# Top-2 MoE, causal forget-gate attention, and top-2 MoE again

A Trainium2 kernel in raw Bass, and a series of changes to it. Each change is traced through the code, then its result is given.

The kernel runs a mixture-of-experts layer, an attention layer with 16 heads, and a second mixture-of-experts layer over one SBUF-resident `x_all`. Each engine has its own program: `run_layers` issues `moe1`, attention and `moe2` as software-pipelined steps cut into parts, and `beside` interleaves parts where two layers overlap. PE writes PSUM banks, ACT copies and exponentiates, DVE does reductions and elementwise work, GpSimd does set-up and some adds, and SP moves data through DRAM. Cross-engine dependences, and many same-engine ones, are ordered by semaphore counts, most of them compared with a value computed from the step index. Attention scores are computed once as queries by keys to get row maxima, and once turned, with the negated maxima as extra contraction rows, for the exponentials.

## The inputs

The reference program's inputs, by name, type and shape:

~~~text
L0_attn_x: float32 [16, 256, 128]
L0_attn_Wq: float32 [128, 128]
L0_attn_Wk: float32 [128, 128]
L0_attn_Wv: float32 [128, 128]
L0_attn_Wo: float32 [128, 128]
L0_attn_Wf: float32 [128, 16]
L0_ffn_Wg: float32 [128, 8]
L0_ffn_We: float32 [8, 128, 128]
L0_ffn_be: float32 [8, 128]
~~~

## The kernel

This version passes the check below. Parts that the changes do not touch are left out, as marked.

~~~python
import concourse.bass as bass
from concourse import mybir
from contextlib import ExitStack
FP32 = mybir.dt.float32
FP32R = mybir.dt.float32r
BF16 = mybir.dt.bfloat16
U32 = mybir.dt.uint32
ALU = mybir.AluOpType
ACT = mybir.ActivationFunctionType
AX = mybir.AxisListType
P = 128
EPS = 1e-5
BANK = 512
def at_least(eng, sem, value):
    if isinstance(value, int) and value <= 0:
        return
    eng.wait_ge(sem, value)
def wait_apart(eng, sem, value, counted):
    eng.wait_ge(sem, value)
    eng.sem_inc(counted, 1)
def run_steps(eng, step, first, last, body, unroll, after=None):
    lo, hi = body
    for i in range(first, lo):
        step(i, i)
        if after is not None:
            after(i)
    with eng.Fori(0, (hi - lo) // unroll) as k:
        for part in range(unroll):
            step(k * unroll + (lo + part), lo + part)
    for i in range(hi, last):
        step(i, i)
def run_layers(eng, moe1, attention, moe2, groups, seqs, after=None):
    def moe_steps(part, first, last, after=None):
        run_steps(eng, lambda i, s: [part(i, s, k) for k in range(4)], first, last, (2, groups - 2), 2, after)
    def beside(order, i_attention, moe, i_moe):
        for at, which in enumerate(order):
            done = order[:at].count(which)
            if which == "a":
                attention(i_attention, i_attention, done)
            else:
                moe(i_moe, i_moe, done)
    moe_steps(moe1, -2, groups - 2, after)
    beside("amamammaaa", -2, moe1, groups - 2)
    beside("amamammaaa", -1, moe1, groups - 1)
    run_steps(eng, lambda i, s: [attention(i, s, k) for k in range(6)], 0, seqs - 1, (2, 2 + (seqs - 4) // 3 * 3), 3)
    beside("amaamamaam", seqs - 1, moe2, -2)
    beside("amaamamaam", seqs, moe2, -1)
    beside("amaamamaam", seqs + 1, moe2, 0)
    moe_steps(moe2, 1, groups)
def constants(nc, ctx, w, c):
    sem = lambda name: ctx.enter_context(nc.semaphore(name))
    experts_in, small_in, bias_in = sem("experts_in"), sem("small_in"), sem("bias_in")
    filled, zeroed, split_hi, bias_hi = sem("filled"), sem("bias_zeroed"), sem("split_hi"), sem("bias_hi")
    pool_made, weights_split = sem("pool_made"), sem("weights_split")
    E, D = c["E"], P
    def load_weights(sp):
        sp.dma_start(c["we"][:, :, :], w["We"].rearrange("e h d -> h e d")).then_inc(experts_in, 16)
        sp.dma_start(c["wg"][:, :], w["Wg"]).then_inc(experts_in, 16)
    def load_rest(sp):
        sp.wait_ge(zeroed, 1)
        for part in range(3):
            for q in range(4):
                row = 32 * part + q * E
                sp.dma_start(c["bias"][row:row + E, q * D:(q + 1) * D], w["be"]).then_inc(bias_in, 16)
        for name in ("Wq", "Wk", "Wv", "Wo", "Wf"):
            sp.dma_start(c[name][:, :], w[name]).then_inc(small_in, 16)
    def make(pool):
        nc.gpsimd.memset(c["minus_half"][:, :], -0.5).then_inc(pool_made, 1)
        nc.gpsimd.memset(c["ident"][:, :], 0.0).then_inc(filled, 1)
        nc.gpsimd.memset(c["bias"][:, :], 0.0).then_inc(zeroed, 1)
        pool.wait_ge(filled, 1)
        nc.gpsimd.affine_select(out=c["ident"][:, :], in_=c["ident"][:, :], compare_op=ALU.not_equal, fill=1.0,
                                base=0, pattern=[[-1, P]], channel_multiplier=1).then_inc(filled, 1)
        nc.gpsimd.iota(c["expert_no"][:, :], pattern=[[1, E]], base=0, channel_multiplier=0,
                       allow_small_or_imprecise_dtypes=True).then_inc(pool_made, 1)
        pool.wait_ge(pool_made, 2)
    def split_high(act):
        nc.scalar.preload_act_table_set("natural_log_exp_and_others")
        act.wait_ge(experts_in, 16 * 2)
        nc.scalar.activation(c["we_hi"][:, :], c["we"][:, :, :].rearrange("p e d -> p (e d)"), ACT.Copy).then_inc(split_hi, 1)
        nc.scalar.activation(c["wg_hi"][:, :], c["wg"][:, :], ACT.Copy).then_inc(split_hi, 1)
    def split_low(dve):
        dve.wait_ge(split_hi, 2)
        nc.vector.tensor_tensor(c["wg_lo"][:, :], c["wg"][:, :], c["wg_hi"][:, :].bitcast(FP32), ALU.subtract)
        nc.vector.tensor_tensor(c["we_lo"][:, :], c["we"][:, :, :].rearrange("p e d -> p (e d)"),
                                c["we_hi"][:, :].bitcast(FP32), ALU.subtract).then_inc(weights_split, 1)
        dve.wait_ge(pool_made, 2)
    def split_bias(dve):
        dve.wait_ge(bias_in, 16 * 12)
        nc.vector.tensor_copy(c["bias_split"][:, :], c["bias"][:, :]).then_inc(bias_hi, 1)
        dve.wait_ge(bias_hi, 1)
        nc.vector.tensor_tensor(c["bias_split"][64:96, :], c["bias"][64:96, :],
                                c["bias_split"][64:96, :].bitcast(FP32), ALU.subtract).then_inc(bias_hi, 1)
    return dict(load_weights=load_weights, load_rest=load_rest, make=make, split_high=split_high,
                split_low=split_low, split_bias=split_bias, filled=filled, small_in=small_in,
                weights_split=weights_split, bias_hi=bias_hi)
def moe_tiles(nc, ctx, E, Q, D):
    sb = lambda name, shape, dt: ctx.enter_context(nc.sbuf_tensor("m_" + name, shape, dt))
    stats = sb("stats", [P, Q, 6], FP32)
    moments = sb("moments", [P, 2, Q, 2], FP32)
    var_eps = sb("var_eps", [P, 2, Q], FP32)
    rstd = sb("rstd", [P, 2, Q], FP32)
    neg_mean = sb("neg_mean", [P, 2, Q], FP32)
    shift = sb("shift", [P, 2, Q], FP32)
    xn = sb("xn", [P, Q, D], FP32)
    xt_hi = sb("xt_hi", [P, 2, Q * P], FP32R)
    xt_lo = sb("xt_lo", [P, 2, Q * P], FP32R)
    best = sb("best", [P, Q, 8], FP32)
    best_no = sb("best_no", [P, Q, 8], U32)
    gap = sb("gap", [P, Q], FP32)
    egap = sb("egap", [P, Q], FP32)
    denom = sb("denom", [P, Q], FP32)
    g12 = sb("g12", [P, 2, Q], FP32)
    hot = sb("hot", [P, 2, Q, E], FP32)
    gates = sb("gates", [P, 2, Q, E], FP32)
    gates3 = sb("gates3", [P, 3, Q * E], FP32R)
    gates_t = sb("gates_t", [3 * Q * E, P], FP32R)
    scaled = sb("scaled", [P, 2, 4, D], FP32)
    pair = sb("pair", [P, 2, 2, D], FP32)
    upper = sb("upper", [P, 2, D], FP32)
    lower = sb("lower", [P, 2, 4, D], FP32)
    return (stats, moments, var_eps, rstd, neg_mean, shift, xn, xt_hi, xt_lo,
            best, best_no, gap, egap, denom, g12, hot,
            gates, gates3, gates_t, scaled, pair, upper, lower)
def moe_layer(nc, ctx, c, made, tiles, banks, x_all, tag, x_dram=None, out_dram=None, before=None):
    E, Q, G = c["E"], 4, x_all.shape[1] // 4
    D = P
    sem = lambda name: ctx.enter_context(nc.semaphore(tag + name))
# ... lines 129 to 146 left out
    low_chain, pair_done, upper_done, upper_used = sem("low_chain"), sem("pair_done"), sem("upper_done"), sem("upper_used")
    stored, waited = sem("stored"), sem("waited")
    CH = 8
    def load_group(sp, g):
        at_least(sp, x_in, g * 16)
        sp.dma_start(x_all[:, bass.ds(g * Q, Q), :],
                     x_dram[bass.ds(g * (Q * P), Q * P), :].rearrange("(q p) d -> p q d", p=P)).then_inc(x_in, 16)
    def store(sp):
        with sp.Fori(0, G) as g:
            sp.wait_ge(upper_used, g * Q + Q)
            sp.dma_start(out_dram[bass.ds(g * (Q * P), Q * P), :].rearrange("(q p) d -> p q d", p=P),
                         x_all[:, bass.ds(g * Q, Q), :]).then_inc(stored, 16)
        sp.wait_ge(stored, 16 * G)
    def gpsimd(pool):
        def add_upper(i, q):
            t = i * Q + q
            pool.wait_ge(high_used, t + 1)
            nc.gpsimd.tensor_tensor(pair[:, q % 2], scaled[:, q % 2, 0:2], scaled[:, q % 2, 2:4],
                                    ALU.add).then_inc(pair_done, 1)
            pool.wait_ge(pair_done, t + 1)
            at_least(pool, upper_used, t - 1)
            nc.gpsimd.tensor_tensor(upper[:, q % 2], pair[:, q % 2, 0], pair[:, q % 2, 1],
                                    ALU.add).then_inc(upper_done, 1)
        def part(i, s, q):
            N, B, b, n = s + 2 < G, 0 <= s, s % 2, i + 3
            if B:
                add_upper(i, q)
            if q == 0 and N:
                pool.wait_ge(eps_done, n)
                nc.gpsimd.tensor_tensor(rstd[:, b], var_eps[:, b], c["minus_half"][:, 0:Q],
                                        ALU.pow).then_inc(rstd_done, 1)
                pool.wait_ge(rstd_done, n)
                nc.gpsimd.tensor_tensor(shift[:, b], neg_mean[:, b], rstd[:, b], ALU.mult).then_inc(shift_done, 1)
        return part
    def scalar(act):
        def experts(i, s, q):
            t = i * Q + q
            act.wait_ge(y_ready, t + 1)
            at_least(act, pair_done, t - 1)
            for j in range(4):
                last = nc.scalar.activation(scaled[:, q % 2, j], y_high[q % 2][:, j * D:(j + 1) * D], ACT.Copy,
                                            scale=gates[:, s % 2, q, 4 + j:5 + j])
            last.then_inc(high_used, 1)
        def part(i, s, q):
            b, n = s % 2, i + 3
            N, A, B = s + 2 < G, -1 <= s and s + 1 < G, 0 <= s
            if q == 0 and B:
                act.wait_ge(gates_t_ready, i + 1)
                nc.scalar.activation(gates_t[:, :], gates_t_view, ACT.Copy).then_inc(gates_t_copied, 1)
            if q == 3 and N:
                act.wait_ge(xt_ready, n)
                nc.scalar.activation(xt_hi[:, b], xt_bank[:, :], ACT.Copy).then_inc(hi_ready, 1)
            if B:
                experts(i, s, q)
            if q == 1 and A:
                act.wait_ge(chain, (i + 1) * CH + 2)
                nc.scalar.activation(egap[:, :], gap[:, :], ACT.Exp).then_inc(egap_ready, 1)
            if q == 1 and N:
                act.wait_ge(shift_done, n)
                for k in range(Q):
                    last = nc.scalar.activation(xn[:, k], x_all[:, bass.ds((i + 2) * Q + k, 1), :].rearrange("p a d -> p (a d)"),
                                                ACT.Identity, scale=rstd[:, b, k:k + 1], bias=shift[:, b, k:k + 1])
                last.then_inc(xn_done, 1)
        return part
    def vector(dve):
        tile = lambda t: x_all[:, bass.ds(t, 1), :].rearrange("p a d -> p (a d)")
        every = c["expert_no"][:, :].unsqueeze(1).unsqueeze(1).broadcast_to([P, 2, Q, E])
        def expert(i, s, q, j):
# ... lines 215 to 219 left out
            nc.vector.scalar_tensor_tensor(out=lower[:, q % 2, j], in0=y_low[q % 2][:, j * D:(j + 1) * D],
                                           scalar=gates[:, s % 2, q, j:j + 1],
                                           in1=tile(t) if j == 0 else lower[:, q % 2, j - 1],
                                           op0=ALU.mult, op1=ALU.add).then_inc(low_chain, 1)
        def finish(t, q):
            dve.wait_ge(upper_done, t + 1)
            dve.wait_ge(low_chain, t * 4 + 4)
            nc.vector.tensor_tensor(tile(t), lower[:, q % 2, 3], upper[:, q % 2], ALU.add).then_inc(upper_used, 1)
        def after_link(n, k):
            dve.wait_ge(chain, (n - 1) * CH + k)
        def part(i, s, q):
            N, A, B = s + 2 < G, -1 <= s and s + 1 < G, 0 <= s
            a, b, m, n = (s + 1) % 2, s % 2, i + 3, i + 2
            flat = gates[:, a].rearrange("p q e -> p (q e)")
            if q == 0 and N:
                if x_dram is not None:
                    dve.wait_ge(x_in, m * 16)
                else:
                    dve.wait_ge(before["x_done"], 2 * m)
                for k in range(Q):
                    last = nc.vector.bn_stats(stats[:, k], tile((i + 2) * Q + k))
                last.then_inc(stat_done, 1)
            if q == 0 and B:
                dve.wait_ge(bias_ready, i + 1)
                xg = x_all[:, bass.ds(i * Q, Q), :].rearrange("p q d -> p (q d)")
                nc.vector.tensor_tensor(xg, xg, bias_bank[:, :], ALU.add).then_inc(bias_added, 1)
            if q == 0 and N:
                wait_apart(dve, stat_done, m, waited)
                for k in range(Q):
                    last = nc.vector.bn_aggr(moments[:, b, k], stats[:, k])
                last.then_inc(mom_done, 1)
            if B:
                if q == 0:
                    dve.wait_ge(bias_added, i + 1)
                expert(i, s, q, 0)
            if q == 0 and N:
                dve.wait_ge(mom_done, m)
                nc.vector.tensor_scalar(neg_mean[:, b], moments[:, b, :, 0], -1.0, None, ALU.mult)
                nc.vector.tensor_scalar(var_eps[:, b], moments[:, b, :, 1], EPS, None, ALU.add).then_inc(eps_done, 1)
            if q == 1 and A:
                wait_apart(dve, logits_ready, n, waited)
                for k in range(Q):
                    last = nc.vector.max(best[:, k], logits[:, k])
                last.then_inc(chain, 1)
            if q == 2 and A:
# ... lines 265 to 267 left out
                dve.wait_ge(egap_ready, n)
                nc.vector.tensor_scalar(denom[:, :], egap[:, :], 2.0, 2.0, ALU.mult, ALU.add).then_inc(chain, 1)
            if q == 3 and A:
                after_link(n, 6)
                nc.vector.tensor_tensor(gates[:, a], hot[:, 0], hot[:, 1], ALU.add).then_inc(chain, 1)
            if B:
                expert(i, s, q, 1)
# ... lines 275 to 283 left out
            if q == 3 and A:
                after_link(n, 7)
                nc.vector.tensor_copy(gates3[:, 0:3:2], flat.unsqueeze(1).broadcast_to([P, 2, Q * E])).then_inc(chain, 1)
            if B:
                expert(i, s, q, 2)
# ... lines 289 to 301 left out
            if q == 2 and A:
                after_link(n, 5)
                nc.vector.tensor_tensor(hot[:, :, :, :], hot[:, :, :, :],
                                        g12[:, :, :].unsqueeze(3).broadcast_to([P, 2, Q, E]), ALU.mult).then_inc(chain, 1)
            if q == 3 and s == G - 1:
                finish(G * Q - 1, 1)
        return part
    def tensor(pe):
        def experts(i, s, q):
            t = i * Q + q
            b = s % 2
            at_least(pe, low_chain, (t - 1) * 4)
            at_least(pe, high_used, t - 1)
            hi, lo = xt_hi[:, b, q * P:(q + 1) * P], xt_lo[:, b, q * P:(q + 1) * P]
            H = 4 * D
            for k, (x_part, w_part) in enumerate(((hi, c["we_hi"]), (hi, c["we_lo"]), (lo, c["we_hi"]))):
                nc.tensor.matmul(y_low[q % 2][:, :], x_part, w_part[:, 0:H], start=k == 0, stop=k == 2)
                last = nc.tensor.matmul(y_high[q % 2][:, :], x_part, w_part[:, H:2 * H], start=k == 0, stop=k == 2)
            last.then_inc(y_ready, 1)
        def part(i, s, q):
            a, n = (s + 1) % 2, i + 2
            N, A, B = s + 2 < G, -1 <= s and s + 1 < G, 0 <= s
            if s == -1 and q == 0 and x_dram is not None:
                pe.wait_ge(made["weights_split"], 1)
            if s == -2 and q == 3 and x_dram is not None:
                pe.wait_ge(made["filled"], 2)
            if s == 0 and q == 0 and x_dram is None:
                pe.wait_ge(before["attn_done"], 4 * G - 1)
                pe.wait_ge(before["wt_exp"], 2 * G * 12)
            if B:
                experts(i, s, q)
            if q == 0 and B:
                pe.wait_ge(gates_ready, i + 1)
                nc.tensor.transpose(gates_t_view, gates3[:, :, :].rearrange("p k n -> p (k n)").bitcast(FP32),
                                    c["ident"][:, :]).then_inc(gates_t_ready, 1)
                pe.wait_ge(gates_t_copied, i + 1)
                if A:
                    pe.wait_ge(lo_ready, n)
                if s == 0 and x_dram is not None:
                    pe.wait_ge(made["bias_hi"], 2)
                nc.tensor.matmul(bias_bank[:, :], gates_t[:, :], c["bias_split"][:, :],
                                 start=True, stop=True).then_inc(bias_ready, 1)
            if q == 1 and A:
                pe.wait_ge(lo_ready, n)
                for k in range(Q):
                    hi, lo = xt_hi[:, a, k * P:(k + 1) * P], xt_lo[:, a, k * P:(k + 1) * P]
                    nc.tensor.matmul(logits[:, k], hi, c["wg_hi"][:, :], start=True, stop=False)
                    nc.tensor.matmul(logits[:, k], hi, c["wg_lo"][:, :], start=False, stop=False)
                    last = nc.tensor.matmul(logits[:, k], lo, c["wg_hi"][:, :], start=False, stop=True)
                last.then_inc(logits_ready, 1)
            if q == 3 and N:
                pe.wait_ge(xn_done, i + 3)
                if B:
                    pe.wait_ge(bias_added, i + 1)
                else:
                    at_least(pe, lo_ready, n)
                for k in range(Q):
                    last = nc.tensor.transpose(xt_bank[:, k * P:(k + 1) * P], xn[:, k], c["ident"][:, :])
                last.then_inc(xt_ready, 1)
        return part
    return dict(load_group=load_group, store=store, gpsimd=gpsimd, scalar=scalar, vector=vector, tensor=tensor,
                tiles_done=upper_used, high_used=high_used)
def attention_layer(nc, ctx, c, made, banks, x_all, S_LEN, before):
    H, D = c["H"], P
    NSEQ = x_all.shape[1] // 2
    HD = D // H
    NG, NU = 4, H // 4
    ROWS = 3 * HD + 2
    KR = NG * ROWS
    KM = KR + 2
    SCALE = float(HD) ** -0.5
    N = S_LEN
    sb = lambda name, shape, dt: ctx.enter_context(nc.sbuf_tensor("a_" + name, shape, dt))
    sem = lambda name: ctx.enter_context(nc.semaphore("a_" + name))
# ... lines 376 to 400 left out
    weights = [sb(f"weights{n}", [P, 8, P], FP32) for n in range(3)]
    out_t = sb("out_t", [P, 2, NU * P], FP32)
    recip = sb("recip", [P, 2, H], FP32)
    attn = sb("attn", [P, 2, H, HD], FP32)
    attn_t = sb("attn_t", [P, N], FP32)
    ident16 = sb("ident16", [P, P], BF16)
    mask16 = sb("mask16", [P, 4, P], BF16)
    mask16_t = sb("mask16_t", [P, 4, P], BF16)
    score_bank = banks[0:2]
    wt_bank = banks[2:4]
    out_bank = banks[4:6]
    side_bank = banks[6]
    proj_bank = banks[7]
# ... lines 414 to 418 left out
    f_ready, f_copied, neg_abs_done = sem("f_ready"), sem("f_copied"), sem("neg_abs_done")
    exp_done, log_done, log_sig_done = sem("exp_done"), sem("log_done"), sem("log_sig_done")
    c_done, c_hi_done, c_lo_done = sem("c_done"), sem("c_hi_done"), sem("c_lo_done")
    qk_ready, qk_hi_done, qk_lo_done = sem("qk_ready"), sem("qk_hi_done"), sem("qk_lo_done")
    v_ready, v_copied = sem("v_ready"), sem("v_copied")
    rows_in = sem("rows_in")
    scores_ready, max_done = sem("scores_ready"), sem("max_done")
    max_t_ready, max_hi_done, max_lo_done = sem("max_t_ready"), sem("max_hi_done"), sem("max_lo_done")
    max_in = [sem("max_in0"), sem("max_in1")]
    wt_ready, wt_exp, av_done = sem("wt_ready"), sem("wt_exp"), sem("av_done")
    out_copied, turned_ready = sem("out_copied"), sem("turned_ready")
    recip_done, attn_done = sem("recip_done"), sem("attn_done")
    attn_t_ready, attn_t_copied = sem("attn_t_ready"), sem("attn_t_copied")
    proj_ready, proj_added = sem("proj_ready"), sem("proj_added")
    dve_waited, sp_waited = sem("dve_waited"), sem("sp_waited")
    k_stored, q_stored, c_stored, w_ordered = sem("k_stored"), sem("q_stored"), sem("c_stored"), sem("w_ordered")
    LOADS = NG + 1
    raw = lambda tile: tile[(slice(None),) * len(tile.shape)].bitcast(FP32)
    q_dram = nc.dram_tensor("q_stage", (3, NG, 3 * HD, NU, N), FP32, kind="Internal").ap()
    k_dram = nc.dram_tensor("k_stage", (3, NG, ROWS, NU, N), FP32, kind="Internal").ap()
    def constant_rows(sp):
        sp.wait_ge(zeroed, 4)
        ones = ones_r[:, :].bitcast(FP32).rearrange("r (u n) -> r u n", u=NU)
        for b in range(3):
            for g in range(NG):
                sp.dma_start(raw(q_rows[b])[ROWS * g + 3 * HD:ROWS * (g + 1), NU * g:NU * (g + 1), :], ones).then_inc(ones_in, 16)
            sp.dma_start(raw(k_rows[b])[KR:KM, :, :], ones).then_inc(ones_in, 16)
    def sync(sp):
        def max_rows(i, s, t):
            for part, parts_done in enumerate((max_hi_done, max_lo_done)):
                sp.wait_ge(parts_done, i * 2 + t + 1)
                sp.dma_start(raw(q_rows[s % 3])[KR + part:KR + part + 1, :, t * P:(t + 1) * P],
                             raw(max_t[t])[:, part, :]).then_inc(max_in[t], 16)
        def step(i, s):
            if 0 <= s - 1 < NSEQ:
                max_rows(i - 1, s - 1, 1)
            if 0 <= s + 1 < NSEQ:
                b, n = (s + 1) % 3, i + 2
                if 0 <= s:
                    wait_apart(sp, scores_ready, i * 12 + 1, sp_waited)
                at_least(sp, wt_ready, (i - 1) * 12)
                sp.wait_ge(q_stored, n * 16 * 3)
# ... lines 461 to 464 left out
                sp.wait_ge(c_stored, n * 16 * 2)
                sp.dma_start(raw(k_rows[b])[0:KR, :, :], k_dram[b].rearrange("g r u n -> (g r) u n")).then_inc(rows_in, 16)
            if 0 <= s < NSEQ:
                max_rows(i, s, 0)
# ... lines 469 to 480 left out
        run_steps(sp, step, -2, NSEQ + 2, (2, 2 + (NSEQ - 4) // 3 * 3), 3)
    def set_up_rows(pool, b):
        nc.gpsimd.memset(q_rows[b][:, :, :].bitcast(U32), 0).then_inc(zeroed, 1)
    def set_up_columns(pool):
        for b in range(3):
            nc.gpsimd.memset(v_sb[b][:, :, :, HD + 1:], 0.0)
            nc.gpsimd.memset(v_sb[b][:, :, :, HD:HD + 1], 1.0)
    def set_up_masks(pool):
        nc.gpsimd.memset(ones_r[:, :].bitcast(FP32), 1.0).then_inc(zeroed, 1)
        nc.gpsimd.memset(ones_row[:, :], 1.0)
        nc.gpsimd.memset(zero_row[:, :], 0.0)
        nc.gpsimd.memset(ident16[:, :], 0.0)
        nc.gpsimd.memset(mask16_t[:, :, :], 0.0)
        nc.gpsimd.memset(mask16[:, :, :], 0.0).then_inc(set_up, 1)
        pool.wait_ge(set_up, 1)
        nc.gpsimd.affine_select(out=ident16[:, :], in_=ident16[:, :], compare_op=ALU.not_equal, fill=1.0,
                                base=0, pattern=[[-1, P]], channel_multiplier=1)
        nc.gpsimd.affine_select(out=mask16_t[:, :, :], in_=mask16_t[:, :, :], compare_op=ALU.is_ge, fill=-1e30,
                                base=0, pattern=[[0, 4], [1, P]], channel_multiplier=-1)
        nc.gpsimd.affine_select(out=mask16[:, :, :], in_=mask16[:, :, :], compare_op=ALU.is_ge, fill=-1e30,
                                base=0, pattern=[[0, 4], [-1, P]], channel_multiplier=1).then_inc(set_up, 1)
        pool.wait_ge(set_up, 2)
    def gpsimd(pool):
        def part(i, s, j):
            if j == 0 and 0 <= s + 2 < NSEQ:
                n = i + 3
                pool.wait_ge(eps_done, n)
                nc.gpsimd.tensor_tensor(rstd[:, :], var_eps[:, :], c["minus_half"][:, 0:2], ALU.pow).then_inc(rstd_done, 1)
            if j == 5 and 0 <= s + 2 < NSEQ:
                n = i + 3
                pool.wait_ge(c_done, n)
                at_least(pool, c_stored, (n - 1) * 16 * 2)
                nc.gpsimd.tensor_tensor(c_parts[:, 0], neg_c[:, :], zero_row[:, :], ALU.add).then_inc(c_hi_done, 1)
                pool.wait_ge(c_hi_done, n)
                nc.gpsimd.tensor_tensor(c_parts[:, 1], neg_c[:, :], c_parts[:, 0].bitcast(FP32), ALU.subtract).then_inc(c_lo_done, 1)
        return part
    def order_columns(act):
        act.wait_ge(made["small_in"], 16 * 5)
        for ordered, name in ((wq_gdu, "Wq"), (wk_gdu, "Wk")):
            nc.scalar.activation(ordered[:, :].rearrange("p (g d u) -> p g d u", g=NG, u=NU),
                                 c[name][:, :].rearrange("p (g u d) -> p g d u", g=NG, u=NU), ACT.Copy).then_inc(w_ordered, 1)
    def scalar(act):
        def copy_max(i, s, t):
            act.wait_ge(max_t_ready, i * 2 + t + 1)
            at_least(act, max_in[t], i * 32)
            nc.scalar.activation(max_t[t][:, 0], side_bank[0:H, 0:P], ACT.Copy).then_inc(max_hi_done, 1)
        def exp(i, s, n):
# ... lines 528 to 531 left out
            nc.scalar.activation(weights[n // 2 % 3][:, half:half + 4, :].rearrange("p h n -> p (h n)"),
                                 wt_bank[n % 2][:, :], ACT.Exp).then_inc(wt_exp, 1)
        def copy_out(i, s, t):
            act.wait_ge(av_done, i * 6 + (6 if t else 2))
            nc.scalar.activation(out_t[:, t], out_bank[t][:, :], ACT.Copy).then_inc(out_copied, 1)
        def part(i, s, j):
            S, X, T = 0 <= s < NSEQ, 0 <= s - 1 < NSEQ, 0 <= s - 2 < NSEQ
            V, F, n = 0 <= s + 1 < NSEQ, 0 <= s + 2 < NSEQ, i + 3
            if j == 0 and X:
                copy_max(i - 1, s - 1, 1)
            if j == 2 and V:
                act.wait_ge(v_ready, i + 2)
                at_least(act, av_done, (i - 1) * 6)
                nc.scalar.activation(v_sb[(s + 1) % 3][:, :, :, 0:HD].rearrange("p t h d -> p (t h) d"),
                                     side_bank[:, 0:2 * D].rearrange("p (n d) -> p n d", d=HD), ACT.Copy).then_inc(v_copied, 1)
            if j == 3 and S:
                copy_max(i, s, 0)
            if j == 3 and F:
                act.wait_ge(f_ready, n)
                nc.scalar.activation(f[:, :], proj_bank[0:H, 0:N], ACT.Copy).then_inc(f_copied, 1)
            if j == 4 and F:
                act.wait_ge(qk_ready, n)
                at_least(act, q_stored, (n - 1) * 16 * 3)
                at_least(act, k_stored, (n - 1) * 16 * 3)
                nc.scalar.activation(q_parts[:, 0, :], q_ps, ACT.Copy, scale=SCALE)
                nc.scalar.activation(k_parts[:, 0, :], k_ps, ACT.Copy).then_inc(qk_hi_done, 1)
            if X:
                exp(i - 1, s - 1, 2 * j)
            if j == 2 and F:
                act.wait_ge(xt_ready, n)
                nc.scalar.activation(xt[:, :], proj_bank[:, 0:N], ACT.Copy).then_inc(xt_copied, 1)
            if X:
                exp(i - 1, s - 1, 2 * j + 1)
            if j == 4 and X:
                copy_out(i - 1, s - 1, 0)
            if j == 2 and T:
                copy_out(i - 2, s - 2, 1)
            if j == 4 and F:
                act.wait_ge(neg_abs_done, n)
                nc.scalar.activation(exp_f[:, :], neg_abs[:, :], ACT.Exp).then_inc(exp_done, 1)
                act.wait_ge(exp_done, n)
                nc.scalar.activation(log_f[:, :], exp_f[:, :], ACT.Ln, bias=1.0).then_inc(log_done, 1)
            if j == 4 and T:
                act.wait_ge(attn_t_ready, i - 1)
                nc.scalar.activation(attn_t[:, :], side_bank[:, 0:N], ACT.Copy).then_inc(attn_t_copied, 1)
        return part
    def vector(dve):
        def tile(t):
            return x_all[:, bass.ds(t, 1), :].rearrange("p a d -> p (a d)")
        def row_max(i, s, p):
            dve.wait_ge(scores_ready, i * 12 + p + 1)
            t, first, heads = (0, 4 * p, 4) if p < 4 else (1, 2 * (p - 4), 2)
            nc.vector.tensor_reduce(neg_max[:, t, first:first + heads],
                                    score_bank[p % 2][:, :].rearrange("p (h n) -> p h n", h=heads),
                                    AX.X, ALU.max, negate=True).then_inc(max_done, 1)
        def low_max(i, s, t):
            dve.wait_ge(max_hi_done, i * 2 + t + 1)
            nc.vector.tensor_tensor(max_t[t][:, 1], side_bank[0:H, 0:P], max_t[t][:, 0].bitcast(FP32),
                                    ALU.subtract).then_inc(max_lo_done, 1)
        def normalise(i, s, t):
            dve.wait_ge(turned_ready, i * 2 + t + 1)
# ... lines 593 to 595 left out
            nc.vector.tensor_tensor(attn[:, t].rearrange("p (g u) d -> p u g d", u=NU),
                                    out[:, :, 0:HD].rearrange("p (u g) d -> p u g d", u=NU),
                                    recip[:, t].rearrange("p (u g) -> p u g", u=NU).unsqueeze(3).broadcast_to([P, NU, NG, HD]),
                                    ALU.mult).then_inc(attn_done, 1)
        def part(i, s, j):
            S, X, T, F = 0 <= s < NSEQ, 0 <= s - 1 < NSEQ, 0 <= s - 2 < NSEQ, 0 <= s + 2 < NSEQ
            n = i + 3
            if S:
                row_max(i, s, 2 * j)
            if j == 0 and X:
                low_max(i - 1, s - 1, 1)
            if S:
                row_max(i, s, 2 * j + 1)
            if j == 0 and F:
                if s <= 0:
                    dve.wait_ge(before["tiles_done"], 2 * (s + 3) if s < 0 else 2 * NSEQ)
                for t in range(2):
                    last = nc.vector.bn_stats(stats[:, t], tile((i + 2) * 2 + t))
                last.then_inc(stat_done, 1)
                wait_apart(dve, stat_done, n, dve_waited)
                for t in range(2):
                    last = nc.vector.bn_aggr(moments[:, t], stats[:, t])
                last.then_inc(mom_done, 1)
                dve.wait_ge(mom_done, n)
                nc.vector.tensor_scalar(var_eps[:, :], moments[:, :, 1], EPS, None, ALU.add).then_inc(eps_done, 1)
            if j == 1 and F:
                dve.wait_ge(rstd_done, n)
                for t in range(2):
                    last = nc.vector.tensor_scalar(xn[:, t], tile((i + 2) * 2 + t), moments[:, t, 0:1], rstd[:, t:t + 1],
                                                   ALU.subtract, ALU.mult)
                last.then_inc(xn_done, 1)
            if j == 3 and S:
                low_max(i, s, 0)
            if j == 3 and F:
                dve.wait_ge(f_copied, n)
                nc.vector.scalar_tensor_tensor(out=neg_abs[:, :], in0=f[:, :], scalar=-1.0, in1=f[:, :],
                                               op0=ALU.mult, op1=ALU.min).then_inc(neg_abs_done, 1)
            if j == 3 and T:
                normalise(i - 2, s - 2, 1)
            if j == 4 and F:
                dve.wait_ge(qk_hi_done, n)
                nc.vector.scalar_tensor_tensor(out=q_parts[:, 1, :], in0=q_ps, scalar=SCALE,
                                               in1=q_parts[:, 0, :].bitcast(FP32), op0=ALU.mult, op1=ALU.subtract).then_inc(qk_lo_done, 1)
                nc.vector.tensor_tensor(k_parts[:, 1, :], k_ps, k_parts[:, 0, :].bitcast(FP32),
                                        ALU.subtract).then_inc(qk_lo_done, 1)
            if j == 5 and F:
                dve.wait_ge(log_done, n)
                nc.vector.scalar_tensor_tensor(out=log_sig[:, :], in0=f[:, :], scalar=0.0, in1=log_f[:, :],
                                               op0=ALU.min, op1=ALU.subtract).then_inc(log_sig_done, 1)
                dve.wait_ge(log_sig_done, n)
                at_least(dve, c_lo_done, n - 1)
                nc.vector.tensor_tensor_scan(neg_c[:, :], ones_row[:, :], log_sig[:, :], 0.0,
                                             ALU.mult, ALU.subtract).then_inc(c_done, 1)
            if j == 5 and X:
                normalise(i - 1, s - 1, 0)
            if j == 5 and T:
                dve.wait_ge(proj_ready, i - 1)
                pair = x_all[:, bass.ds((i - 2) * 2, 2), :].rearrange("p t d -> p (t d)")
                nc.vector.tensor_tensor(pair, pair, side_bank[:, 0:2 * D], ALU.add).then_inc(proj_added, 1)
        return part
    def tensor(pe):
        def scores(i, s, p):
            at_least(pe, max_done, i * 12 + p - 1)
            b, bank = s % 3, score_bank[p % 2]
            t, first, heads = (0, 4 * p, 4) if p < 4 else (1, 2 * (p - 4), 2)
            keys = (t + 1) * P
            for n in range(heads):
                h = first + n
                nc.tensor.matmul(bank[:, n * keys:(n + 1) * keys], q_rows[b][0:KR, h, t * P:(t + 1) * P],
                                 k_rows[b][0:KR, h % NU, 0:keys], start=n == 0, stop=False, skip_group_check=True)
            own = bank[:, :].rearrange("p (h n) -> p h n", h=heads)[:, :, keys - P:keys]
            nc.tensor.matmul(own, ident16[:, :], mask16[:, 0:heads, :], start=False, stop=True,
                             skip_group_check=True).then_inc(scores_ready, 1)
        def turned_scores(i, s, n):
            if n == 0:
                pe.wait_ge(max_in[0], (i + 1) * 32)
            if n == 4:
                pe.wait_ge(max_in[1], (i + 1) * 32)
            at_least(pe, wt_exp, i * 12 + n - 1)
            b, bank = s % 3, wt_bank[n % 2]
            t, u, jt = (0, n, 0) if n < 4 else (1, (n - 4) // 2, n % 2)
            diagonal = jt == t
            last = nc.tensor.matmul(bank[:, :], k_rows[b][0:KM, u, jt * P:(jt + 1) * P],
                                    q_rows[b][0:KM, u:H:NU, t * P:(t + 1) * P], start=True, stop=not diagonal)
            if diagonal:
                last = nc.tensor.matmul(bank[:, :], ident16[:, :], mask16_t[:, :, :], start=False, stop=True)
            last.then_inc(wt_ready, 1)
        def times_v(i, s, k):
            pe.wait_ge(wt_exp, i * 12 + 2 * k + 2)
            if k == 0:
                at_least(pe, attn_done, i * 2 - 1)
# ... lines 687 to 700 left out
        def turn_max(i, s, t):
            pe.wait_ge(max_done, i * 12 + (12 if t else 4))
            nc.tensor.transpose(side_bank[0:H, 0:P], neg_max[:, t],
                                c["ident"][:, :]).then_inc(max_t_ready, 1)
        def part(i, s, j):
            S, X, T = 0 <= s < NSEQ, 0 <= s - 1 < NSEQ, 0 <= s - 2 < NSEQ
# ... lines 707 to 709 left out
            if s == 0 and j == 0:
                pe.wait_ge(set_up, 2)
                pe.wait_ge(ones_in, 16 * 3 * (NG + 1))
                pe.wait_ge(before["tiles_done"], 2 * NSEQ)
                pe.wait_ge(before["high_used"], 2 * NSEQ)
            if j == 0 and S:
                pe.wait_ge(rows_in, (i + 1) * 16 * LOADS)
# ... lines 717 to 751 left out
            if j == 4 and T:
# ... lines 753 to 756 left out
                else:
                    pe.wait_ge(proj_added, i - 2)
                pe.wait_ge(attn_done, (i - 1) * 2)
                for t in range(2):
                    last = nc.tensor.transpose(side_bank[:, t * P:(t + 1) * P],
# ... lines 762 to 767 left out
            if j == 2 and F:
                pe.wait_ge(xt_copied, n)
                nc.tensor.matmul(proj_bank[0:H, 0:N], c["Wf"][:, :], xt[:, :], start=True, stop=True).then_inc(f_ready, 1)
            if j == 3 and F:
                pe.wait_ge(f_copied, n)
                nc.tensor.matmul(q_ps, wq_gdu[:, :], xt[:, :], start=True, stop=True)
                nc.tensor.matmul(k_ps, wk_gdu[:, :], xt[:, :], start=True, stop=True).then_inc(qk_ready, 1)
            if j == 5 and T:
                pe.wait_ge(attn_t_copied, i - 1)
                for t in range(2):
                    last = nc.tensor.matmul(side_bank[:, t * D:(t + 1) * D], attn_t[:, t * P:(t + 1) * P], c["Wo"][:, :],
                                            start=True, stop=True)
                last.then_inc(proj_ready, 1)
        return part
    return dict(constant_rows=constant_rows, sync=sync, set_up_rows=set_up_rows, set_up_columns=set_up_columns, set_up_masks=set_up_masks,
                order_columns=order_columns, gpsimd=gpsimd, scalar=scalar, vector=vector, tensor=tensor,
                x_done=proj_added, attn_done=attn_done, wt_exp=wt_exp)
def program(nc, x, Wq, Wk, Wv, Wo, Wf, Wg, We, be, out):
    B, N, D = x.shape
    H, E = Wf.shape[1], Wg.shape[1]
    T = B * N // P
    x_rows = x.rearrange("b n d -> (b n) d")
    out_rows = out.rearrange("b n d -> (b n) d")
    with ExitStack() as ctx:
        sb = lambda name, shape, dt: ctx.enter_context(nc.sbuf_tensor(name, shape, dt))
        banks = [ctx.enter_context(nc.psum_tensor(f"bank{i}", [P, BANK], FP32)) for i in range(8)]
# ... lines 794 to 807 left out
        Q, G = 4, T // 4
# ... lines 809 to 815 left out
        def _(sp):
            moe1["load_group"](sp, 0)
            made["load_weights"](sp)
            moe1["load_group"](sp, 1)
            made["load_rest"](sp)
            with sp.Fori(2, G) as g:
                moe1["load_group"](sp, g)
            attention["constant_rows"](sp)
            attention["sync"](sp)
            moe2["store"](sp)
        @block.gpsimd
        def _(pool):
            made["make"](pool)
            attention["set_up_rows"](pool, 0)
            def after(i):
                if i == -2:
                    attention["set_up_rows"](pool, 1)
                    attention["set_up_columns"](pool)
                if i == -1:
                    attention["set_up_rows"](pool, 2)
                    attention["set_up_masks"](pool)
            run_layers(pool, moe1["gpsimd"](pool), attention["gpsimd"](pool), moe2["gpsimd"](pool), G, B, after)
        @block.scalar
        def _(act):
            made["split_high"](act)
            def after(i):
                if i == -1:
                    attention["order_columns"](act)
            run_layers(act, moe1["scalar"](act), attention["scalar"](act), moe2["scalar"](act), G, B, after)
        @block.vector
        def _(dve):
            def after(i):
                if i == -2:
                    made["split_low"](dve)
                    made["split_bias"](dve)
            run_layers(dve, moe1["vector"](dve), attention["vector"](dve), moe2["vector"](dve), G, B, after)
        @block.tensor
        def _(pe):
            run_layers(pe, moe1["tensor"](pe), attention["tensor"](pe), moe2["tensor"](pe), G, B)
_INS = ["L0_attn_x", "L0_attn_Wq", "L0_attn_Wk", "L0_attn_Wv", "L0_attn_Wo", "L0_attn_Wf",
        "L0_ffn_Wg", "L0_ffn_We", "L0_ffn_be"]
def kernel(**inputs):
# ... lines 858 to 863 left out
    for name in _INS:
        a = _np.ascontiguousarray(inputs[name])
        arrays[f"in_{name}"] = a
        args.append(nc.dram_tensor(f"in_{name}", a.shape, _mybir.dt.from_np(a.dtype), kind="ExternalInput").ap())
    x = arrays["in_L0_attn_x"]
    args.append(nc.dram_tensor("out_x", x.shape, _mybir.dt.from_np(x.dtype), kind="ExternalOutput").ap())
# ... lines 870 to 873 left out
~~~

## The check

Each version is built for the chip and then run in the instruction-level simulator with its race detector on. The run must end, and the outputs must be finite and agree with the reference within bounds. A version can fail by a data race (a PSUM bank conflict among them), a semaphore race, a deadlock, NaN or inf, wrong values, a read of memory that it has not written, or a refusal by the build. The simulator fills memory that was never written with NaN and refuses most reads of bytes that still belong to an earlier tile.

## Change 1, to the kernel above

~~~diff
--- before.py
+++ after.py
@@ -404,7 +404,9 @@
     attn = sb("attn", [P, 2, H, HD], FP32)
     attn_t = sb("attn_t", [P, N], FP32)
     ident16 = sb("ident16", [P, P], BF16)
-    mask16 = sb("mask16", [P, 4, P], BF16)
+    mask16 = sb("mask16", [P, 2, P], BF16)
+    mask32 = sb("mask32", [P, P], FP32)
+    masked = sb("masked", [P, 4, 4, P], FP32)
     mask16_t = sb("mask16_t", [P, 4, P], BF16)
     score_bank = banks[0:2]
     wt_bank = banks[2:4]
@@ -422,7 +424,7 @@
     qk_ready, qk_hi_done, qk_lo_done = sem("qk_ready"), sem("qk_hi_done"), sem("qk_lo_done")
     v_ready, v_copied = sem("v_ready"), sem("v_copied")
     rows_in = sem("rows_in")
-    scores_ready, max_done = sem("scores_ready"), sem("max_done")
+    scores_ready, masked_done, max_done = sem("scores_ready"), sem("masked_done"), sem("max_done")
     max_t_ready, max_hi_done, max_lo_done = sem("max_t_ready"), sem("max_hi_done"), sem("max_lo_done")
     max_in = [sem("max_in0"), sem("max_in1")]
     wt_ready, wt_exp, av_done = sem("wt_ready"), sem("wt_exp"), sem("av_done")
@@ -491,14 +493,17 @@
         nc.gpsimd.memset(zero_row[:, :], 0.0)
         nc.gpsimd.memset(ident16[:, :], 0.0)
         nc.gpsimd.memset(mask16_t[:, :, :], 0.0)
+        nc.gpsimd.memset(mask32[:, :], 0.0)
         nc.gpsimd.memset(mask16[:, :, :], 0.0).then_inc(set_up, 1)
         pool.wait_ge(set_up, 1)
         nc.gpsimd.affine_select(out=ident16[:, :], in_=ident16[:, :], compare_op=ALU.not_equal, fill=1.0,
                                 base=0, pattern=[[-1, P]], channel_multiplier=1)
         nc.gpsimd.affine_select(out=mask16_t[:, :, :], in_=mask16_t[:, :, :], compare_op=ALU.is_ge, fill=-1e30,
                                 base=0, pattern=[[0, 4], [1, P]], channel_multiplier=-1)
+        nc.gpsimd.affine_select(out=mask32[:, :], in_=mask32[:, :], compare_op=ALU.is_ge, fill=-1e30,
+                                base=0, pattern=[[-1, P]], channel_multiplier=1)
         nc.gpsimd.affine_select(out=mask16[:, :, :], in_=mask16[:, :, :], compare_op=ALU.is_ge, fill=-1e30,
-                                base=0, pattern=[[0, 4], [-1, P]], channel_multiplier=1).then_inc(set_up, 1)
+                                base=0, pattern=[[0, 2], [-1, P]], channel_multiplier=1).then_inc(set_up, 1)
         pool.wait_ge(set_up, 2)
     def gpsimd(pool):
         def part(i, s, j):
@@ -578,12 +583,20 @@
     def vector(dve):
         def tile(t):
             return x_all[:, bass.ds(t, 1), :].rearrange("p a d -> p (a d)")
+        def mask_scores(i, s, p):
+            dve.wait_ge(scores_ready, i * 12 + p + 1)
+            nc.vector.tensor_tensor(masked[:, p], score_bank[p % 2][:, :].rearrange("p (h n) -> p h n", h=4),
+                                    mask32[:, :].unsqueeze(1).broadcast_to([P, 4, P]), ALU.add).then_inc(masked_done, 1)
         def row_max(i, s, p):
-            dve.wait_ge(scores_ready, i * 12 + p + 1)
-            t, first, heads = (0, 4 * p, 4) if p < 4 else (1, 2 * (p - 4), 2)
-            nc.vector.tensor_reduce(neg_max[:, t, first:first + heads],
-                                    score_bank[p % 2][:, :].rearrange("p (h n) -> p h n", h=heads),
-                                    AX.X, ALU.max, negate=True).then_inc(max_done, 1)
+            if p < 4:
+                dve.wait_ge(masked_done, i * 4 + p + 1)
+                nc.vector.tensor_reduce(neg_max[:, 0, 4 * p:4 * p + 4], masked[:, p],
+                                        AX.X, ALU.max, negate=True).then_inc(max_done, 1)
+            else:
+                dve.wait_ge(scores_ready, i * 12 + p + 1)
+                nc.vector.tensor_reduce(neg_max[:, 1, 2 * (p - 4):2 * (p - 3)],
+                                        score_bank[p % 2][:, :].rearrange("p (h n) -> p h n", h=2),
+                                        AX.X, ALU.max, negate=True).then_inc(max_done, 1)
         def low_max(i, s, t):
             dve.wait_ge(max_hi_done, i * 2 + t + 1)
             nc.vector.tensor_tensor(max_t[t][:, 1], side_bank[0:H, 0:P], max_t[t][:, 0].bitcast(FP32),
@@ -600,13 +613,18 @@
         def part(i, s, j):
             S, X, T, F = 0 <= s < NSEQ, 0 <= s - 1 < NSEQ, 0 <= s - 2 < NSEQ, 0 <= s + 2 < NSEQ
             n = i + 3
+            if S and j < 2:
+                mask_scores(i, s, 2 * j)
+            if j == 0 and X:
+                low_max(i - 1, s - 1, 1)
+            if S and j < 2:
+                mask_scores(i, s, 2 * j + 1)
             if S:
                 row_max(i, s, 2 * j)
-            if j == 0 and X:
-                low_max(i - 1, s - 1, 1)
-            if S:
                 row_max(i, s, 2 * j + 1)
             if j == 0 and F:
+                if s == -2:
+                    dve.wait_ge(set_up, 2)
                 if s <= 0:
                     dve.wait_ge(before["tiles_done"], 2 * (s + 3) if s < 0 else 2 * NSEQ)
                 for t in range(2):
@@ -655,17 +673,22 @@
         return part
     def tensor(pe):
         def scores(i, s, p):
-            at_least(pe, max_done, i * 12 + p - 1)
+            if 2 <= p < 6:
+                pe.wait_ge(masked_done, i * 4 + p - 1)
+            else:
+                at_least(pe, max_done, i * 12 + p - 1)
             b, bank = s % 3, score_bank[p % 2]
             t, first, heads = (0, 4 * p, 4) if p < 4 else (1, 2 * (p - 4), 2)
             keys = (t + 1) * P
             for n in range(heads):
                 h = first + n
-                nc.tensor.matmul(bank[:, n * keys:(n + 1) * keys], q_rows[b][0:KR, h, t * P:(t + 1) * P],
-                                 k_rows[b][0:KR, h % NU, 0:keys], start=n == 0, stop=False, skip_group_check=True)
-            own = bank[:, :].rearrange("p (h n) -> p h n", h=heads)[:, :, keys - P:keys]
-            nc.tensor.matmul(own, ident16[:, :], mask16[:, 0:heads, :], start=False, stop=True,
-                             skip_group_check=True).then_inc(scores_ready, 1)
+                last = nc.tensor.matmul(bank[:, n * keys:(n + 1) * keys], q_rows[b][0:KR, h, t * P:(t + 1) * P],
+                                        k_rows[b][0:KR, h % NU, 0:keys], start=n == 0, stop=t == 0 and n == heads - 1,
+                                        skip_group_check=True)
+            if t == 1:
+                own = bank[:, :].rearrange("p (h n) -> p h n", h=heads)[:, :, P:2 * P]
+                last = nc.tensor.matmul(own, ident16[:, :], mask16[:, :, :], start=False, stop=True, skip_group_check=True)
+            last.then_inc(scores_ready, 1)
         def turned_scores(i, s, n):
             if n == 0:
                 pe.wait_ge(max_in[0], (i + 1) * 32)
~~~

The causal mask for the first query tile moves from a PE matmul to a DVE add of `mask32` into `masked`, from which `row_max` then reads. Two things are to be checked: whether `masked_done` and `max_done` together let `scores` reuse each `score_bank` only after its last read, and whether `mask32` and each slot of `masked` are complete before DVE reads them.

PE's group `p` reuses `score_bank[p % 2]` from group `p - 2`. For `p` from 2 to 5, that group is 0 to 3, whose only reader is now `mask_scores`; its add is increment `i * 4 + (p - 2) + 1` of `masked_done`, exactly the awaited `i * 4 + p - 1`. For `p` from 6 to 11 the reader is `row_max`, and `at_least(pe, max_done, i * 12 + p - 1)` counts through group `p - 2`. For `p` 0 and 1 the same line counts the previous sequence's groups 10 and 11. Each bank is released by its last read.

Pool fills `mask32` ahead of the `mask16` operations that raise `set_up`, and each Q7 core is strict FIFO. DVE waits for 2 at `s == -2`; its first `mask_scores` is at `s == 0`. `row_max` waits for `masked_done` at `i * 4 + p + 1`, its own slot's add. A slot's next write follows `scores_ready` of matmuls issued after PE awaited `i * 12 - 1` reductions, so the earlier read has finished.

Verdict: it passes the check.

Result: the version passed the check.

## Change 2, on top of change 1

~~~diff
--- before.py
+++ after.py
@@ -585,7 +585,7 @@
             return x_all[:, bass.ds(t, 1), :].rearrange("p a d -> p (a d)")
         def mask_scores(i, s, p):
             dve.wait_ge(scores_ready, i * 12 + p + 1)
-            nc.vector.tensor_tensor(masked[:, p], score_bank[p % 2][:, :].rearrange("p (h n) -> p h n", h=4),
+            nc.vector.tensor_tensor(masked[:, p % 2], score_bank[p % 2][:, :].rearrange("p (h n) -> p h n", h=4),
                                     mask32[:, :].unsqueeze(1).broadcast_to([P, 4, P]), ALU.add).then_inc(masked_done, 1)
         def row_max(i, s, p):
             if p < 4:
~~~

`mask_scores` now writes its result to `masked[:, p % 2]` instead of `masked[:, p]`, so the four score groups share two slots. Two things are to be checked: whether each slot has been reduced before the group two later overwrites it, and whether the slot of `masked` that `row_max` reads for each `p` is the one `mask_scores` wrote for it.

On DVE, part 0 issues `mask_scores` for groups 0 and 1, then `row_max` for 0 and 1; part 1 repeats this for groups 2 and 3. `row_max` 0 therefore reads slot 0 ahead of the write by `mask_scores` 2, and `row_max` 1 reads slot 1 ahead of `mask_scores` 3, in a queue that the Trainium skill's PSUM page calls strict FIFO. In program order, sharing two slots overwrites nothing still to be reduced.

`row_max` keeps its address: for `p < 4` it reduces `masked[:, p]`. For `p` 0 and 1, `p % 2` equals `p`, so reader and writer agree. For `p` 2 the add goes to slot 0 and for `p` 3 to slot 1, so slots 2 and 3 of `[P, 4, 4, P]` have no writer at all.

In sequence 0, part 1, `dve.wait_ge(masked_done, i * 4 + p + 1)` asks for 3 and the third add supplies it. The reduction then reads slot 2, which was never written. On a chip, heads 8 to 15 would get meaningless maxima for the first query tile.

Verdict: it reads memory that it has not written, or goes out of bounds.

Result: the version read memory that it had not written, or went out of bounds.

~~~text
RuntimeError: Attempt to read data for sbuf tensor a_masked (id: 88) accessed memory that's uninitialized
~~~

## Change 3, to the kernel above

~~~diff
--- before.py
+++ after.py
@@ -779,9 +779,9 @@
                                             start=True, stop=True)
                 last.then_inc(proj_ready, 1)
         return part
-    return dict(constant_rows=constant_rows, sync=sync, set_up_rows=set_up_rows, set_up_columns=set_up_columns, set_up_masks=set_up_masks,
-                order_columns=order_columns, gpsimd=gpsimd, scalar=scalar, vector=vector, tensor=tensor,
-                x_done=proj_added, attn_done=attn_done, wt_exp=wt_exp)
+    return dict(constant_rows=constant_rows, sync=sync, set_up_rows=set_up_rows, set_up_masks=set_up_masks,
+                           order_columns=order_columns, gpsimd=gpsimd, scalar=scalar, vector=vector, tensor=tensor,
+                           x_done=proj_added, attn_done=attn_done, wt_exp=wt_exp)
 def program(nc, x, Wq, Wk, Wv, Wo, Wf, Wg, We, be, out):
     B, N, D = x.shape
     H, E = Wf.shape[1], Wg.shape[1]
@@ -826,13 +826,10 @@
         @block.gpsimd
         def _(pool):
             made["make"](pool)
-            attention["set_up_rows"](pool, 0)
             def after(i):
-                if i == -2:
-                    attention["set_up_rows"](pool, 1)
-                    attention["set_up_columns"](pool)
-                if i == -1:
-                    attention["set_up_rows"](pool, 2)
+                if i < 1:
+                    attention["set_up_rows"](pool, i + 2)
+                else:
                     attention["set_up_masks"](pool)
             run_layers(pool, moe1["gpsimd"](pool), attention["gpsimd"](pool), moe2["gpsimd"](pool), G, B, after)
         @block.scalar
@@ -847,6 +844,7 @@
             def after(i):
                 if i == -2:
                     made["split_low"](dve)
+                if i == -1:
                     made["split_bias"](dve)
             run_layers(dve, moe1["vector"](dve), attention["vector"](dve), moe2["vector"](dve), G, B, after)
         @block.tensor
~~~

The GpSimd set-up calls are respread over the first four `moe1` steps, `set_up_columns` leaves the returned dict and the call list, and `split_bias` runs one step later. Two things are to be checked: whether `bias_hi` still reaches 2 without DVE and PE waiting on each other, and whether every column of `v_sb` that the attention reads is written beforehand.

`split_bias` now follows DVE's `moe1` steps -2 and -1. In both, `B` is false, so DVE awaits no `bias_ready`, and PE takes its `bias_hi` wait only at `s == 0`; the `logits_ready` at 1 that DVE awaits comes from PE's step -1. `split_bias` itself waits for `bias_in` at 192, twelve DMAs that SP issues after Pool's memset, and its two operations raise `bias_hi` to 2. No circle forms. Pool's four calls still bring `zeroed` to 4.

`v_sb` had two printed writers. ACT copies into `v_sb[(s + 1) % 3][:, :, :, 0:HD]`; `set_up_columns` put 1.0 into column `HD` and 0.0 into `HD + 1:`. The latter is still defined, but nothing returns or calls it, so those columns of all three buffers stay unwritten.

ACT waits on `av_done` before refilling a buffer, because the product behind that semaphore reads `v_sb`. `normalise` crops its turned result to `out[:, :, 0:HD]` and scales by `recip`, so the product spans the further columns, the ones column giving the weight sums. Sequence 0's product reads `v_sb[0]` with those columns never written.

Verdict: it reads memory that it has not written, or goes out of bounds.

Result: the version read memory that it had not written, or went out of bounds.

~~~text
RuntimeError: Attempt to read data for sbuf tensor a_v0 (id: 72) accessed memory that's partially uninitialized
~~~

## Change 4, to the kernel above

~~~diff
--- before.py
+++ after.py
@@ -404,7 +404,9 @@
     attn = sb("attn", [P, 2, H, HD], FP32)
     attn_t = sb("attn_t", [P, N], FP32)
     ident16 = sb("ident16", [P, P], BF16)
-    mask16 = sb("mask16", [P, 4, P], BF16)
+    mask16 = sb("mask16", [P, 2, P], BF16)
+    mask32 = sb("mask32", [P, P], FP32)
+    masked = sb("masked", [P, 4, 4, P], FP32)
     mask16_t = sb("mask16_t", [P, 4, P], BF16)
     score_bank = banks[0:2]
     wt_bank = banks[2:4]
@@ -422,7 +424,7 @@
     qk_ready, qk_hi_done, qk_lo_done = sem("qk_ready"), sem("qk_hi_done"), sem("qk_lo_done")
     v_ready, v_copied = sem("v_ready"), sem("v_copied")
     rows_in = sem("rows_in")
-    scores_ready, max_done = sem("scores_ready"), sem("max_done")
+    scores_ready, masked_done, max_done = sem("scores_ready"), sem("masked_done"), sem("max_done")
     max_t_ready, max_hi_done, max_lo_done = sem("max_t_ready"), sem("max_hi_done"), sem("max_lo_done")
     max_in = [sem("max_in0"), sem("max_in1")]
     wt_ready, wt_exp, av_done = sem("wt_ready"), sem("wt_exp"), sem("av_done")
@@ -491,14 +493,17 @@
         nc.gpsimd.memset(zero_row[:, :], 0.0)
         nc.gpsimd.memset(ident16[:, :], 0.0)
         nc.gpsimd.memset(mask16_t[:, :, :], 0.0)
+        nc.gpsimd.memset(mask32[:, :], 0.0)
         nc.gpsimd.memset(mask16[:, :, :], 0.0).then_inc(set_up, 1)
         pool.wait_ge(set_up, 1)
         nc.gpsimd.affine_select(out=ident16[:, :], in_=ident16[:, :], compare_op=ALU.not_equal, fill=1.0,
                                 base=0, pattern=[[-1, P]], channel_multiplier=1)
         nc.gpsimd.affine_select(out=mask16_t[:, :, :], in_=mask16_t[:, :, :], compare_op=ALU.is_ge, fill=-1e30,
                                 base=0, pattern=[[0, 4], [1, P]], channel_multiplier=-1)
+        nc.gpsimd.affine_select(out=mask32[:, :], in_=mask32[:, :], compare_op=ALU.is_ge, fill=-1e30,
+                                base=0, pattern=[[-1, P]], channel_multiplier=1)
         nc.gpsimd.affine_select(out=mask16[:, :, :], in_=mask16[:, :, :], compare_op=ALU.is_ge, fill=-1e30,
-                                base=0, pattern=[[0, 4], [-1, P]], channel_multiplier=1).then_inc(set_up, 1)
+                                base=0, pattern=[[0, 2], [-1, P]], channel_multiplier=1).then_inc(set_up, 1)
         pool.wait_ge(set_up, 2)
     def gpsimd(pool):
         def part(i, s, j):
@@ -661,11 +666,13 @@
             keys = (t + 1) * P
             for n in range(heads):
                 h = first + n
-                nc.tensor.matmul(bank[:, n * keys:(n + 1) * keys], q_rows[b][0:KR, h, t * P:(t + 1) * P],
-                                 k_rows[b][0:KR, h % NU, 0:keys], start=n == 0, stop=False, skip_group_check=True)
-            own = bank[:, :].rearrange("p (h n) -> p h n", h=heads)[:, :, keys - P:keys]
-            nc.tensor.matmul(own, ident16[:, :], mask16[:, 0:heads, :], start=False, stop=True,
-                             skip_group_check=True).then_inc(scores_ready, 1)
+                last = nc.tensor.matmul(bank[:, n * keys:(n + 1) * keys], q_rows[b][0:KR, h, t * P:(t + 1) * P],
+                                        k_rows[b][0:KR, h % NU, 0:keys], start=n == 0, stop=t == 0 and n == heads - 1,
+                                        skip_group_check=True)
+            if t == 1:
+                own = bank[:, :].rearrange("p (h n) -> p h n", h=heads)[:, :, P:2 * P]
+                last = nc.tensor.matmul(own, ident16[:, :], mask16[:, :, :], start=False, stop=True, skip_group_check=True)
+            last.then_inc(scores_ready, 1)
         def turned_scores(i, s, n):
             if n == 0:
                 pe.wait_ge(max_in[0], (i + 1) * 32)
~~~

`scores` issues the `mask16` matmul only for the second query tile, and `mask32`, `masked` and `masked_done` are declared, with `mask32` filled on GpSimd. Two things are to be checked: whether `scores_ready` still rises once per group after its last matmul, and whether the scores that `row_max` reduces for the first query tile have their future keys masked.

For `t == 0`, `last` is the fourth head's matmul; for `t == 1` it is the `mask16` matmul over two heads. One `last.then_inc(scores_ready, 1)` follows either, and PE's matmuls complete in program order. So the count still rises 12 times per sequence, after each group's final write, as `row_max` expects.

`row_max` still reduces `score_bank[p % 2]` for `p < 4`, and no printed line adds `mask32` there, so all 128 keys enter each maximum. The two ones rows in `q_rows` meet the key rows holding `neg_c`, a running sum of `-log_sig`, so later keys score higher. A step is 0.69 where `f` is 0 and 1 where `f` is about -0.54; with steps in that range, query 0, whose only allowed key is 0, sees key 127 ahead by 88 to 127 from this term.

`max_rows` carries that negated maximum into `turned_scores`, where `mask16_t` does remove future keys. The allowed weights of early queries become values like e^-127, which is zero in fp32. Their sum is zero, and its reciprocal in `recip` is infinite.

Verdict: it produces NaN or inf.

Result: the version produced NaN or inf.

~~~text
NonfiniteError: a_recip has 4456 nonfinite elements, 27.197265625%
~~~
